# A change to a kernel

A Trainium2 kernel in Tile for eight cores. Each change is traced through the code before it is run; then its result is given, and at the end why.

## The inputs

From the reference program:

~~~python
kernel_name = 'mk_flamingo_gated_d1_seqx_r4_c527e0'
~~~

The reference program's inputs, by name, type and shape, before any split over the cores:

~~~text
x: bfloat16 [8, 112, 256]
ctx_1024: bfloat16 [8, 375, 256]
g_xattn: bfloat16 [1]
g_ffn: bfloat16 [1]
L0_xattn_gamma_x: bfloat16 [256]
L0_xattn_beta_x: bfloat16 [256]
L0_xattn_gamma_l: bfloat16 [256]
L0_xattn_beta_l: bfloat16 [256]
L0_xattn_Wq: bfloat16 [256, 512]
L0_xattn_Wkv: bfloat16 [256, 1024]
L0_xattn_Wo: bfloat16 [512, 256]
L0_ffn_Wg: bfloat16 [256, 8]
L0_ffn_W1: bfloat16 [8, 256, 1024]
L0_ffn_b1: bfloat16 [8, 1024]
L0_ffn_W2: bfloat16 [8, 1024, 256]
L0_ffn_b2: bfloat16 [8, 256]
~~~

## The kernel

This version passes the check below.

~~~python
import numpy as np
import ml_dtypes
import concourse.bass as bass
import concourse.tile as tile
from concourse import mybir
from concourse.libnrt import ArmIdentity, get_dma_mask_from_physical
BF = mybir.dt.bfloat16
F32 = mybir.dt.float32
ACT = mybir.ActivationFunctionType
ALU = mybir.AluOpType
AX = mybir.AxisListType
S, D, C, H, HD, INNER, NE, F = 112, 256, 375, 8, 64, 512, 8, 1024
T = C + S
KT = ((0, 128), (128, 128), (256, 119), (375, 112))
EPS = 1e-5
def input_shard_spec():
    cores = ("core_a", "core_b", "hbm")
    return {"x": (cores, None, None), "ctx_1024": (cores, None, None)}
def _consts():
    half = HD // 2
    inv = 1.0 / 10000.0 ** (np.arange(0, HD, 2, dtype=np.float32) / HD)
    th = np.arange(C, dtype=np.float32)[None, :] * inv[:, None]
    c, s = np.cos(th), np.sin(th)
    cos = np.ones((128, T), np.float32)
    cos[:, :C] = np.tile(c, (4, 1))
    sin = np.concatenate([s, -s, s, -s], axis=0)
    swap = np.zeros((128, 128), np.float32)
    for r in range(128):
        swap[r, r ^ half] = 1.0
    eye = np.eye(128, dtype=np.float32)
    return np.concatenate([eye, swap, cos, sin], axis=1).astype(ml_dtypes.bfloat16)
def kernel(tc, ins, outs):
    nc = tc.nc
    out = outs[0]
    v, a, g, pe, sp = nc.vector, nc.scalar, nc.gpsimd, nc.tensor, nc.sync
    cst_d = nc.inline_tensor(_consts(), name="cst")
    x_d = ins["x"][0]
    ctx_d = ins["ctx_1024"][0]
    wkv = ins["L0_xattn_Wkv"].rearrange("(k p) n -> p k n", p=128)
    from contextlib import ExitStack
    with ExitStack() as es:
        cp = es.enter_context(tc.tile_pool(name="cp", bufs=1))
        wp = es.enter_context(tc.tile_pool(name="wp", bufs=3))
        pp = es.enter_context(tc.tile_pool(name="pp", bufs=2, space=bass.MemoryType.PSUM))
        ctx = cp.tile([128, 3, D], BF, name="ctx")
        xin = cp.tile([128, D], BF, name="xin")
        idsw = cp.tile([128, 256], BF, name="idsw")
        cst = cp.tile([128, T + C], BF, name="cst")
        wk = cp.tile([128, 2, INNER], BF, name="wk")
        wv = cp.tile([128, 2, INNER], BF, name="wv")
        wq = cp.tile([128, 2, INNER], BF, name="wq")
        wo = cp.tile([128, 4, D], BF, name="wo")
        wg = cp.tile([128, 2, NE], BF, name="wg")
        gb = cp.tile([128, 8], BF, name="gb")
        vec = cp.tile([64, 128], BF, name="vec")
        gs = cp.tile([128, 2], BF, name="gs")
        b2 = cp.tile([NE, D], BF, name="b2")
        w1 = [cp.tile([128, 2, F], BF, name=f"w1_{e}") for e in range(NE)]
        w2 = [cp.tile([128, 8, D], BF, name=f"w2_{e}") for e in range(NE)]
        sp.dma_start(ctx[:, 0:2, :], ctx_d[0:256].rearrange("(t p) d -> p t d", p=128))
        a.dma_start(xin[0:S, :], x_d)
        sp.dma_start(ctx[0:119, 2, :], ctx_d[256:375])
        a.dma_start(idsw[:], cst_d[:, 0:256])
        for i, n in ((2, "gamma_l"), (3, "beta_l"), (0, "gamma_x"), (1, "beta_x")):
            g.dma_start(gb[:, 2 * i:2 * i + 2], ins["L0_xattn_" + n].rearrange("(k p) -> p k", p=128))
        sp.dma_start(wq[:], ins["L0_xattn_Wq"].rearrange("(k p) n -> p k n", p=128))
        sp.dma_start(wk[:], wkv[:, :, 0:INNER])
        sp.dma_start(cst[:], cst_d[:, 256:])
        sp.dma_start(wv[:], wkv[:, :, INNER:])
        sp.dma_start(gs[:, 0:1], ins["g_xattn"][:].partition_broadcast(128))
        sp.dma_start(gs[:, 1:2], ins["g_ffn"][:].partition_broadcast(128))
        sp.dma_start(wo[:], ins["L0_xattn_Wo"].rearrange("(k p) n -> p k n", p=128))
        sp.dma_start(vec[:], ins["L0_ffn_b1"].rearrange("e (j p) -> (e j) p", p=128))
        sp.dma_start(wg[:], ins["L0_ffn_Wg"].rearrange("(k p) n -> p k n", p=128))
        sp.dma_start(b2[:], ins["L0_ffn_b2"][:])
        for e in range(NE):
            sp.dma_start(w1[e][:], ins["L0_ffn_W1"][e].rearrange("(k p) n -> p k n", p=128))
            sp.dma_start(w2[e][:], ins["L0_ffn_W2"][e].rearrange("(k p) n -> p k n", p=128))
        order = es.enter_context(ExitStack())
        order.enter_context(tc.manual_schedule(engines={
            mybir.EngineType.PE, mybir.EngineType.Activation, mybir.EngineType.DVE, mybir.EngineType.Pool}))
        idn, swap = idsw[:, 0:128], idsw[:, 128:256]
        cos, sin = cst[:, 0:T], cst[:, T:T + C]
        warm = cp.tile([128, 512], BF, name="warm")
        v.memset(warm[:], 0.0)
        def dummy(n, cols, tag, bufs):
            wps = pp.tile([128, 512], F32, name="wps", tag=tag, bufs=bufs)
            for i in range(n):
                pe.matmul(wps[:, 0:cols], warm[:, 0:128], warm[:, 0:cols], start=True, stop=True)
        dummy(10, 512, "av", 1)
        mhalf = cp.tile([128, 4], F32, name="mhalf")
        v.memset(mhalf[:], -0.5)
        econst = cp.tile([128, 8], F32, name="econst")
        v.memset(econst[:], float(np.e))
        pw = cp.tile([128, 1], F32, name="pw")
        g.tensor_tensor(pw[:], econst[:, 0:1], mhalf[:, 0:1], ALU.pow)
        mv = cp.tile([128, 4, 2], F32, name="mv")
        v.memset(mv[:], 1.0)
        KP = 488
        xT = cp.tile([128, 2, KP], BF, name="xT")
        v.memset(xT[:, :, T:KP], 0.0)
        ps = [cp.tile([128, KP], BF, name=f"p_{h}") for h in range(H)]
        for h in range(H):
            v.memset(ps[h][:, T:KP], 0.0)
        v1 = [cp.tile([128, H, HD + 1], BF, name=f"v1_{t}") for t in range(4)]
        for t in range(4):
            v.memset(v1[t][:, :, HD:HD + 1], 1.0)
        var = cp.tile([128, 4], F32, name="var")
        rstd = cp.tile([128, 4], F32, name="rstd")
        nrm = [cp.tile([128, D], BF, name=f"nrm_{t}") for t in range(4)]
        srcs = [(xin[0:S, :], S), (ctx[:, 0, :], 128), (ctx[:, 1, :], 128), (ctx[0:119, 2, :], 119)]
        def stats(i):
            ap, n = srcs[i]
            st = wp.tile([128, 6], F32, name="st", bufs=4)
            v.bn_stats(st[0:n, :], ap)
            return st, n
        def aggr(i, st):
            v.bn_aggr(mv[0:st[1], i, :], st[0][0:st[1], :])
        def normalise(i):
            ap, n = srcs[i]
            v.tensor_scalar(nrm[i][0:n, :], ap, mv[0:n, i, 0:1], rstd[0:n, i:i + 1], ALU.subtract, ALU.mult)
        s1 = stats(1)
        s0 = stats(0)
        aggr(1, s1)
        aggr(0, s0)
        v.tensor_scalar(var[:, 0:1], mv[:, 0:1, 1], 1.0 + EPS, EPS * EPS, ALU.mult, ALU.add)
        v.tensor_scalar(var[:, 1:2], mv[:, 1:2, 1], EPS, None, ALU.add)
        g.tensor_tensor(rstd[:, 0:2], var[:, 0:2], mhalf[:, 0:2], ALU.pow)
        s2 = stats(2)
        s3 = stats(3)
        aggr(2, s2)
        aggr(3, s3)
        v.tensor_scalar(var[:, 2:4], mv[:, 2:4, 1], EPS, None, ALU.add)
        g.tensor_tensor(rstd[:, 2:4], var[:, 2:4], mhalf[:, 2:4], ALU.pow)
        normalise(0)
        normalise(1)
        gbf = cp.tile([128, 8], F32, name="gbf")
        v.tensor_copy(gbf[:], gb[:])
        tpl = pp.tile([128, 2, S], BF, name="tpl", tag="av", bufs=1)
        tpc = [pp.tile([128, C], BF, name="tpc", tag="pt") for k in range(2)]
        def transposed(i):
            ap, n = srcs[i]
            for k in range(2):
                dst = tpl[:, k, :] if i == 0 else tpc[k][:, (i - 1) * 128:(i - 1) * 128 + n]
                pe.transpose(dst, nrm[i][0:n, k * 128:(k + 1) * 128], idn[0:n, 0:n])
        transposed(0)
        transposed(1)
        v.tensor_scalar(xT[:, 0, C:T], tpl[:, 0, :], gbf[:, 4:5], gbf[:, 6:7], ALU.mult, ALU.add)
        a.activation(xT[:, 1, C:T], tpl[:, 1, :], ACT.Identity, bias=gbf[:, 7:8], scale=gbf[:, 5:6])
        normalise(2)
        normalise(3)
        qn = cp.tile([128, 4, S], BF, name="qn")
        qs = cp.tile([128, 4, S], BF, name="qs")
        qp = pp.tile([128, 4, S], F32, name="qp", tag="sr", bufs=4)
        for p in range(4):
            for k in range(2):
                pe.matmul(qp[:, p, :], wq[:, k, p * 128:(p + 1) * 128], xT[:, k, C:T], start=(k == 0), stop=(k == 1))
        transposed(2)
        transposed(3)
        v.tensor_scalar(xT[:, 0, 0:C], tpc[0][:], gbf[:, 0:1], gbf[:, 2:3], ALU.mult, ALU.add)
        a.activation(xT[:, 1, 0:C], tpc[1][:], ACT.Identity, bias=gbf[:, 3:4], scale=gbf[:, 1:2])
        a.activation(qn[:], qp[:], ACT.Copy, scale=HD ** -0.5)
        tg = cp.tile([128, 2], F32, name="tg")
        kA = [cp.tile([128, T], BF, name=f"kA_{p}") for p in range(4)]
        kB = [cp.tile([128, C], BF, name=f"kB_{p}") for p in range(4)]
        nm = [cp.tile([128, 1], F32, name=f"nm_{h}") for h in range(H)]
        oT = [cp.tile([128, S], BF, name=f"oT_{p}") for p in range(4)]
        kss = {}
        def kproj(p):
            kp = pp.tile([128, T], F32, name="kp", tag="kp", bufs=1)
            for k in range(2):
                pe.matmul(kp[:], wk[:, k, p * 128:(p + 1) * 128], xT[:, k, 0:T], start=(k == 0), stop=(k == 1))
            kss[p] = wp.tile([128, T], BF, name="ks", bufs=2)
            a.copy(kss[p][:], kp[:])
        def rotate(p, eng):
            v.tensor_tensor(kA[p][:], kss[p][:], cos, ALU.mult)
            eng.tensor_tensor(kB[p][:], kss[p][:, 0:C], sin, ALU.mult)
        srs = {}
        def scores(p):
            for r in range(2):
                srs[2 * p + r] = pp.tile([128, T], F32, name="sr", tag="sr", bufs=4)
            for r in range(2):
                pe.matmul(srs[2 * p + r][0:S, :], qn[r * 64:r * 64 + 64, p, :], kA[p][r * 64:r * 64 + 64, :], start=True, stop=False)
            for r in range(2):
                pe.matmul(srs[2 * p + r][0:S, 0:C], qs[r * 64:r * 64 + 64, p, :], kB[p][r * 64:r * 64 + 64, :], start=False, stop=True)
        def rowmax(h):
            v.tensor_reduce(nm[h][0:S], srs[h][0:S, :], AX.X, ALU.max, negate=True)
        def expo(h):
            a.activation(ps[h][0:S, 0:T], srs[h][0:S, :], ACT.Exp, bias=nm[h][0:S])
        vps = {}
        def vproj(t):
            vps[t] = pp.tile([128, INNER], F32, name="vp", tag="sr", bufs=4)
            for k in range(2):
                pe.matmul(vps[t][0:122, :], xT[:, k, t * 122:t * 122 + 122], wv[:, k, :], start=(k == 0), stop=(k == 1))
        def vevac(t):
            a.copy(v1[t][0:122, :, 0:HD], vps[t][0:122, :].rearrange("p (h c) -> p h c", c=HD))
        pts, pTs = {}, {}
        def ptrans(hs):
            pt = pp.tile([128, len(hs), 4, S], BF, name="pt", tag="pt")
            for i, h in enumerate(hs):
                for t in range(4):
                    pe.transpose(pt[0:122, i, t, :], ps[h][0:S, t * 122:(t + 1) * 122], idn[0:S, 0:S])
            pts[hs] = pt
        def pevac(hs):
            pT = wp.tile([128, len(hs), 4, S], BF, name="pT", bufs=4)
            v.tensor_copy(pT[0:122], pts[hs][0:122])
            for i, h in enumerate(hs):
                pTs[h] = pT[:, i]
        def attend(h, av, slot):
            for t in range(4):
                pe.matmul(av[0:S, slot, :], pTs[h][0:122, t, :], v1[t][0:122, h, :], start=(t == 0), stop=(t == 3))
        ons = {}
        def onorm(p0, n, av):
            rec = wp.tile([128, n, 1], F32, name="rec")
            v.reciprocal(rec[0:S], av[0:S, 0:n, HD:HD + 1])
            on = wp.tile([128, n, HD], BF, name="on")
            v.tensor_tensor(on[0:S], av[0:S, 0:n, 0:HD], rec[0:S].to_broadcast([S, n, HD]), ALU.mult)
            for j in range(n // 2):
                ons[p0 + j] = on[0:S, 2 * j:2 * j + 2, :].rearrange("p h c -> p (h c)")
        def otrans(p, eng):
            otp = pp.tile([128, S], BF, name="otp", tag="pt")
            pe.transpose(otp[:], ons[p], idn[0:S, 0:S])
            if eng is a:
                a.copy(oT[p][:], otp[:])
            else:
                v.tensor_copy(oT[p][:], otp[:])
        kproj(0)
        qsp = pp.tile([128, 4, S], F32, name="qsp", tag="sr", bufs=4)
        pe.matmul(qsp[:].rearrange("p a b -> p (a b)"), swap, qn[:].rearrange("p a b -> p (a b)"), start=True, stop=True)
        a.copy(qs[:], qsp[:])
        rotate(0, v)
        vproj(0)
        kproj(1)
        vproj(1)
        scores(0)
        rotate(1, g)
        vevac(0)
        vproj(2)
        rowmax(0)
        expo(0)
        rowmax(1)
        vevac(1)
        vproj(3)
        expo(1)
        kproj(2)
        rotate(2, g)
        vevac(2)
        scores(1)
        vevac(3)
        every = cp.tile([128, 8, D], BF, name="every")
        ptrans((0, 1))
        rowmax(2)
        expo(2)
        pevac((0, 1))
        rowmax(3)
        expo(3)
        kproj(3)
        rotate(3, g)
        g.memset(every[0:S], 0.0)
        av0 = pp.tile([128, 4, HD + 1], F32, name="av", tag="av", bufs=1)
        attend(0, av0, 0)
        attend(1, av0, 1)
        scores(2)
        ptrans((2, 3))
        rowmax(4)
        expo(4)
        pevac((2, 3))
        attend(2, av0, 2)
        attend(3, av0, 3)
        rowmax(5)
        expo(5)
        scores(3)
        onorm(0, 4, av0)
        ptrans((4,))
        rowmax(6)
        expo(6)
        pevac((4,))
        ptrans((5,))
        rowmax(7)
        expo(7)
        pevac((5,))
        av1 = pp.tile([128, 2, HD + 1], F32, name="av", tag="av", bufs=1)
        attend(4, av1, 0)
        ptrans((6,))
        attend(5, av1, 1)
        pevac((6,))
        onorm(2, 2, av1)
        av2 = pp.tile([128, 2, HD + 1], F32, name="av2", tag="kp", bufs=1)
        ptrans((7,))
        attend(6, av2, 0)
        pevac((7,))
        attend(7, av2, 1)
        otrans(0, a)
        otrans(1, a)
        otrans(2, a)
        a.activation(tg[:], gs[:], ACT.Tanh)
        onorm(3, 2, av2)
        wop = pp.tile([128, D], F32, name="wop", tag="sr", bufs=4)
        for k in range(3):
            pe.matmul(wop[0:S, :], oT[k][:], wo[:, k, :], start=(k == 0), stop=False)
        otrans(3, v)
        pe.matmul(wop[0:S, :], oT[3][:], wo[:, 3, :], start=False, stop=True)
        gl = cp.tile([128, 1], F32, name="gl")
        a.activation(gl[:], econst[:, 0:1], ACT.Gelu)
        x1 = cp.tile([128, D], F32, name="x1")
        v.scalar_tensor_tensor(x1[0:S, :], wop[0:S, :], tg[0:S, 0:1], xin[0:S, :], ALU.mult, ALU.add)
        vt_ps = pp.tile([128, 64], BF, name="vt_ps", tag="pt")
        pe.transpose(vt_ps[:], vec[:], idn[0:64, 0:64])
        vt = cp.tile([128, 64], F32, name="vt")
        a.copy(vt[:], vt_ps[:])
        st2 = cp.tile([128, 6], F32, name="st2")
        mv2 = cp.tile([128, 2], F32, name="mv2")
        va2 = cp.tile([128, 1], F32, name="va2")
        rs2 = cp.tile([128, 1], F32, name="rs2")
        v.bn_stats(st2[0:S], x1[0:S, :])
        v.bn_aggr(mv2[0:S], st2[0:S])
        v.tensor_scalar(va2[0:S], mv2[0:S, 1:2], EPS, None, ALU.add)
        dummy(18, 256, "av", 1)
        g.tensor_tensor(rs2[0:S], va2[0:S], mhalf[0:S, 0:1], ALU.pow)
        xn2 = cp.tile([128, D], BF, name="xn2")
        v.tensor_scalar(xn2[0:S, :], x1[0:S, :], mv2[0:S, 0:1], rs2[0:S], ALU.subtract, ALU.mult)
        xt_ps = pp.tile([128, 2, S], BF, name="xt_ps", tag="pt")
        for k in range(2):
            pe.transpose(xt_ps[:, k, :], xn2[0:S, k * 128:(k + 1) * 128], idn[0:S, 0:S])
        xnT = cp.tile([128, 2, S], BF, name="xnT")
        v.tensor_copy(xnT[:], xt_ps[:])
        lg = pp.tile([128, NE], F32, name="lg", tag="pt")
        for k in range(2):
            pe.matmul(lg[0:S, :], xnT[:, k, :], wg[:, k, :], start=(k == 0), stop=(k == 1))
        yb = cp.tile([128, D], BF, name="yb")
        hts = {}
        def layer1(e):
            hts[e] = wp.tile([128, 8, S], BF, name="hT", bufs=4)
            hb = wp.tile([128, 8, S], BF, name="hb", bufs=3)
            for jj in range(2):
                hp = pp.tile([128, 4, S], F32, name="hp", tag="sr", bufs=4)
                for j4 in range(4):
                    j = jj * 4 + j4
                    for k in range(2):
                        pe.matmul(hp[:, j4, :], w1[e][:, k, j * 128:(j + 1) * 128], xnT[:, k, :], start=(k == 0), stop=(k == 1))
                c = e * 8 + jj * 4
                v.tensor_tensor(hb[:, jj * 4:jj * 4 + 4, :], hp[:], vt[:, c:c + 4].unsqueeze(2).to_broadcast([128, 4, S]), ALU.add)
            a.activation(hts[e][:], hb[:], ACT.Gelu)
        def layer2(e):
            yp = pp.tile([128, D], F32, name="yp", tag="pt")
            for j in range(8):
                pe.matmul(yp[0:S, :], hts[e][:, j, :], w2[e][:, j, :], start=(j == 0), stop=(j == 7))
            dst = yb if e == NE - 1 else acc
            v.scalar_tensor_tensor(dst[0:S, :], yp[0:S, :], P[0:S, e:e + 1], acc[0:S, :], ALU.mult, ALU.add)
        layer1(0)
        top = cp.tile([128, 8], F32, name="top")
        v.max(top[0:S, :], lg[0:S, :])
        mask = cp.tile([128, NE], F32, name="mask")
        v.tensor_scalar(mask[0:S], lg[0:S, :], top[0:S, 1:2], None, ALU.is_ge)
        ld = cp.tile([128, NE], F32, name="ld")
        v.tensor_scalar(ld[0:S], lg[0:S, :], top[0:S, 0:1], None, ALU.subtract)
        ex = cp.tile([128, NE], F32, name="ex")
        g.tensor_tensor(ex[0:S], econst[0:S], ld[0:S], ALU.pow)
        pk = cp.tile([128, NE], F32, name="pk")
        ssum = cp.tile([128, 2], F32, name="ssum")
        v.tensor_tensor(pk[0:S], ex[0:S], mask[0:S], ALU.mult)
        v.tensor_reduce(ssum[0:S, 0:1], ex[0:S], AX.X, ALU.add)
        v.tensor_reduce(ssum[0:S, 1:2], pk[0:S], AX.X, ALU.add)
        den = cp.tile([128, 1], F32, name="den")
        v.scalar_tensor_tensor(den[0:S], ssum[0:S, 0:1], 1e-9, ssum[0:S, 1:2], ALU.mult, ALU.add)
        v.reciprocal(den[0:S], den[0:S])
        P = cp.tile([128, NE], F32, name="P")
        v.tensor_scalar(P[0:S], pk[0:S], den[0:S], tg[0:S, 1:2], ALU.mult, ALU.mult)
        Pb = cp.tile([128, NE], BF, name="Pb")
        v.tensor_copy(Pb[0:S], P[0:S])
        layer1(1)
        ptp = pp.tile([NE, S], BF, name="ptp", tag="pt")
        pe.transpose(ptp[:], Pb[0:S, :], idn[0:S, 0:S])
        PT = cp.tile([NE, S], BF, name="PT")
        v.tensor_copy(PT[:], ptp[:])
        b2p = pp.tile([128, D], F32, name="b2p", tag="kp", bufs=1)
        pe.matmul(b2p[0:S, :], PT[:], b2[:], start=True, stop=True)
        acc = cp.tile([128, D], F32, name="acc")
        v.tensor_tensor(acc[0:S, :], b2p[0:S, :], x1[0:S, :], ALU.add)
        layer2(0)
        for e in range(2, NE):
            layer1(e)
            if e < NE - 1:
                layer2(e - 1)
        layer2(NE - 2)
        layer2(NE - 1)
        order.close()
        n_eng = 8
        with tc.collective(replica_groups=[list(range(8))], shared_outs=[every[0:S]], sems=1) as cc:
            (recv,) = cc.sems
            for arm in tc.SwitchCoreId([mybir.EngineType.Pool], n=128):
                me = arm.logical % 8
                chip = int(arm) - int(arm) % 8
                root = next(k for k in range(chip, chip + 8) if ArmIdentity(k, n=128).logical == arm.logical - me)
                if me == 0:
                    cc.wait_entry_barrier(synchronizes=[every[0:S]])
                    cc.wait_inc(recv, 7 * n_eng, acquire=[every[0:S]])
                else:
                    mask = get_dma_mask_from_physical(int(arm), root)
                    bits = [b for b in range(16) if mask >> b & 1][:n_eng]
                    assert len(bits) == n_eng
                    pa = ArmIdentity(root, n=128).pa
                    cc.remote_dma(every[0:S, me, :], yb[0:S], remote_sem=recv, pid=pa.pnc, routing_id=pa.rid,
                                  dma_engine_mask=sum(1 << b for b in bits))
        sp.dma_start(out[0], yb[0:S])
        sp.dma_start(out[1:8].rearrange("r p f -> p r f"), every[0:S, 1:8, :])
~~~

## The check

Each version is built for the chip and then run in the instruction-level simulator with its race detector on. The run must end, and the outputs must be finite and agree with the reference within bounds. A version can fail by a data race, a semaphore race, a deadlock, NaN or inf, wrong values, a read of memory that it has not written, or a refusal by the build. The simulator fills memory that was never written with NaN and refuses most reads of bytes that still belong to an earlier tile. Tile gives a tile its slot at its first write; tiles of one tag take their slots in the order in which the code first writes them, while other ready work may be reordered; a deadlock over slots is found when the kernel is built.

## Change 1, to the kernel above

~~~diff
--- before.py
+++ after.py
@@ -24,11 +24,8 @@
     cos = np.ones((128, T), np.float32)
     cos[:, :C] = np.tile(c, (4, 1))
     sin = np.concatenate([s, -s, s, -s], axis=0)
-    swap = np.zeros((128, 128), np.float32)
-    for r in range(128):
-        swap[r, r ^ half] = 1.0
     eye = np.eye(128, dtype=np.float32)
-    return np.concatenate([eye, swap, cos, sin], axis=1).astype(ml_dtypes.bfloat16)
+    return np.concatenate([eye, cos, sin], axis=1).astype(ml_dtypes.bfloat16)
 def kernel(tc, ins, outs):
     nc = tc.nc
     out = outs[0]
@@ -44,7 +41,7 @@
         pp = es.enter_context(tc.tile_pool(name="pp", bufs=2, space=bass.MemoryType.PSUM))
         ctx = cp.tile([128, 3, D], BF, name="ctx")
         xin = cp.tile([128, D], BF, name="xin")
-        idsw = cp.tile([128, 256], BF, name="idsw")
+        idsw = cp.tile([128, 128], BF, name="idsw")
         cst = cp.tile([128, T + C], BF, name="cst")
         wk = cp.tile([128, 2, INNER], BF, name="wk")
         wv = cp.tile([128, 2, INNER], BF, name="wv")
@@ -60,12 +57,12 @@
         sp.dma_start(ctx[:, 0:2, :], ctx_d[0:256].rearrange("(t p) d -> p t d", p=128))
         a.dma_start(xin[0:S, :], x_d)
         sp.dma_start(ctx[0:119, 2, :], ctx_d[256:375])
-        a.dma_start(idsw[:], cst_d[:, 0:256])
-        for i, n in ((2, "gamma_l"), (3, "beta_l"), (0, "gamma_x"), (1, "beta_x")):
-            g.dma_start(gb[:, 2 * i:2 * i + 2], ins["L0_xattn_" + n].rearrange("(k p) -> p k", p=128))
+        for i, n, eng in ((2, "gamma_l", g), (3, "beta_l", g), (0, "gamma_x", a), (1, "beta_x", a)):
+            eng.dma_start(gb[:, 2 * i:2 * i + 2], ins["L0_xattn_" + n].rearrange("(k p) -> p k", p=128))
+        sp.dma_start(idsw[:], cst_d[:, 0:128])
         sp.dma_start(wq[:], ins["L0_xattn_Wq"].rearrange("(k p) n -> p k n", p=128))
         sp.dma_start(wk[:], wkv[:, :, 0:INNER])
-        sp.dma_start(cst[:], cst_d[:, 256:])
+        sp.dma_start(cst[:], cst_d[:, 128:])
         sp.dma_start(wv[:], wkv[:, :, INNER:])
         sp.dma_start(gs[:, 0:1], ins["g_xattn"][:].partition_broadcast(128))
         sp.dma_start(gs[:, 1:2], ins["g_ffn"][:].partition_broadcast(128))
@@ -79,7 +76,7 @@
         order = es.enter_context(ExitStack())
         order.enter_context(tc.manual_schedule(engines={
             mybir.EngineType.PE, mybir.EngineType.Activation, mybir.EngineType.DVE, mybir.EngineType.Pool}))
-        idn, swap = idsw[:, 0:128], idsw[:, 128:256]
+        idn = idsw[:]
         cos, sin = cst[:, 0:T], cst[:, T:T + C]
         warm = cp.tile([128, 512], BF, name="warm")
         v.memset(warm[:], 0.0)
@@ -88,12 +85,10 @@
             for i in range(n):
                 pe.matmul(wps[:, 0:cols], warm[:, 0:128], warm[:, 0:cols], start=True, stop=True)
         dummy(10, 512, "av", 1)
-        mhalf = cp.tile([128, 4], F32, name="mhalf")
-        v.memset(mhalf[:], -0.5)
-        econst = cp.tile([128, 8], F32, name="econst")
-        v.memset(econst[:], float(np.e))
+        one = cp.tile([128, 1], F32, name="one")
+        v.memset(one[:], 1.0)
         pw = cp.tile([128, 1], F32, name="pw")
-        g.tensor_tensor(pw[:], econst[:, 0:1], mhalf[:, 0:1], ALU.pow)
+        g.tensor_scalar(pw[:], one[:], EPS, -0.5, ALU.add, ALU.pow)
         mv = cp.tile([128, 4, 2], F32, name="mv")
         v.memset(mv[:], 1.0)
         KP = 488
@@ -123,15 +118,14 @@
         s0 = stats(0)
         aggr(1, s1)
         aggr(0, s0)
-        v.tensor_scalar(var[:, 0:1], mv[:, 0:1, 1], 1.0 + EPS, EPS * EPS, ALU.mult, ALU.add)
-        v.tensor_scalar(var[:, 1:2], mv[:, 1:2, 1], EPS, None, ALU.add)
-        g.tensor_tensor(rstd[:, 0:2], var[:, 0:2], mhalf[:, 0:2], ALU.pow)
+        v.tensor_scalar(var[:, 0:1], mv[:, 0:1, 1], 1.0 + EPS, EPS * EPS - EPS, ALU.mult, ALU.add)
+        v.tensor_copy(var[:, 1:2], mv[:, 1:2, 1])
+        g.tensor_scalar(rstd[:, 0:2], var[:, 0:2], EPS, -0.5, ALU.add, ALU.pow)
         s2 = stats(2)
         s3 = stats(3)
         aggr(2, s2)
         aggr(3, s3)
-        v.tensor_scalar(var[:, 2:4], mv[:, 2:4, 1], EPS, None, ALU.add)
-        g.tensor_tensor(rstd[:, 2:4], var[:, 2:4], mhalf[:, 2:4], ALU.pow)
+        g.tensor_scalar(rstd[:, 2:4], mv[:, 2:4, 1], EPS, -0.5, ALU.add, ALU.pow)
         normalise(0)
         normalise(1)
         gbf = cp.tile([128, 8], F32, name="gbf")
@@ -149,6 +143,10 @@
         a.activation(xT[:, 1, C:T], tpl[:, 1, :], ACT.Identity, bias=gbf[:, 7:8], scale=gbf[:, 5:6])
         normalise(2)
         normalise(3)
+        wqs = cp.tile([128, 16, HD], BF, name="wqs")
+        wqv = wq.rearrange("p k (h c) -> p (k h) c", c=HD)
+        g.tensor_copy(wqs[:, :, 0:32], wqv[:, :, 32:64])
+        g.tensor_copy(wqs[:, :, 32:64], wqv[:, :, 0:32])
         qn = cp.tile([128, 4, S], BF, name="qn")
         qs = cp.tile([128, 4, S], BF, name="qs")
         qp = pp.tile([128, 4, S], F32, name="qp", tag="sr", bufs=4)
@@ -157,17 +155,24 @@
                 pe.matmul(qp[:, p, :], wq[:, k, p * 128:(p + 1) * 128], xT[:, k, C:T], start=(k == 0), stop=(k == 1))
         transposed(2)
         transposed(3)
+        dummy(4, 256, "kp", 1)
+        qsp = pp.tile([128, 4, S], F32, name="qsp", tag="sr", bufs=4)
+        for p in range(4):
+            for k in range(2):
+                pe.matmul(qsp[:, p, :], wqs[:, k * 8 + 2 * p:k * 8 + 2 * p + 2, :].rearrange("p h c -> p (h c)"), xT[:, k, C:T], start=(k == 0), stop=(k == 1))
         v.tensor_scalar(xT[:, 0, 0:C], tpc[0][:], gbf[:, 0:1], gbf[:, 2:3], ALU.mult, ALU.add)
         a.activation(xT[:, 1, 0:C], tpc[1][:], ACT.Identity, bias=gbf[:, 3:4], scale=gbf[:, 1:2])
         a.activation(qn[:], qp[:], ACT.Copy, scale=HD ** -0.5)
+        v.tensor_scalar(qs[:], qsp[:], HD ** -0.5, None, ALU.mult)
+        dummy(4, 256, "kp", 1)
         tg = cp.tile([128, 2], F32, name="tg")
         kA = [cp.tile([128, T], BF, name=f"kA_{p}") for p in range(4)]
         kB = [cp.tile([128, C], BF, name=f"kB_{p}") for p in range(4)]
         nm = [cp.tile([128, 1], F32, name=f"nm_{h}") for h in range(H)]
         oT = [cp.tile([128, S], BF, name=f"oT_{p}") for p in range(4)]
         kss = {}
-        def kproj(p):
-            kp = pp.tile([128, T], F32, name="kp", tag="kp", bufs=1)
+        def kproj(p, tag="kp"):
+            kp = pp.tile([128, T], F32, name="kp", tag=tag, bufs=1)
             for k in range(2):
                 pe.matmul(kp[:], wk[:, k, p * 128:(p + 1) * 128], xT[:, k, 0:T], start=(k == 0), stop=(k == 1))
             kss[p] = wp.tile([128, T], BF, name="ks", bufs=2)
@@ -225,75 +230,70 @@
             else:
                 v.tensor_copy(oT[p][:], otp[:])
         kproj(0)
-        qsp = pp.tile([128, 4, S], F32, name="qsp", tag="sr", bufs=4)
-        pe.matmul(qsp[:].rearrange("p a b -> p (a b)"), swap, qn[:].rearrange("p a b -> p (a b)"), start=True, stop=True)
-        a.copy(qs[:], qsp[:])
+        kproj(1, "av")
         rotate(0, v)
+        rotate(1, g)
         vproj(0)
-        kproj(1)
+        scores(0)
         vproj(1)
-        scores(0)
-        rotate(1, g)
+        rowmax(0)
+        rowmax(1)
         vevac(0)
-        vproj(2)
-        rowmax(0)
+        kproj(2)
         expo(0)
-        rowmax(1)
+        scores(1)
+        expo(1)
         vevac(1)
-        vproj(3)
-        expo(1)
-        kproj(2)
         rotate(2, g)
-        vevac(2)
-        scores(1)
-        vevac(3)
-        every = cp.tile([128, 8, D], BF, name="every")
         ptrans((0, 1))
         rowmax(2)
+        vproj(2)
+        vproj(3)
         expo(2)
+        kproj(3)
         pevac((0, 1))
+        vevac(2)
+        rotate(3, g)
         rowmax(3)
         expo(3)
-        kproj(3)
-        rotate(3, g)
+        vevac(3)
+        scores(2)
+        every = cp.tile([128, 8, D], BF, name="every")
         g.memset(every[0:S], 0.0)
         av0 = pp.tile([128, 4, HD + 1], F32, name="av", tag="av", bufs=1)
         attend(0, av0, 0)
         attend(1, av0, 1)
-        scores(2)
-        ptrans((2, 3))
         rowmax(4)
         expo(4)
-        pevac((2, 3))
-        attend(2, av0, 2)
-        attend(3, av0, 3)
+        ptrans((2, 3))
         rowmax(5)
         expo(5)
         scores(3)
-        onorm(0, 4, av0)
-        ptrans((4,))
+        pevac((2, 3))
         rowmax(6)
         expo(6)
-        pevac((4,))
-        ptrans((5,))
+        attend(2, av0, 2)
+        attend(3, av0, 3)
+        ptrans((4, 5))
         rowmax(7)
         expo(7)
-        pevac((5,))
-        av1 = pp.tile([128, 2, HD + 1], F32, name="av", tag="av", bufs=1)
+        pevac((4, 5))
+        onorm(0, 4, av0)
+        ptrans((6,))
+        av1 = pp.tile([128, 2, HD + 1], F32, name="av1", tag="kp", bufs=1)
         attend(4, av1, 0)
-        ptrans((6,))
         attend(5, av1, 1)
         pevac((6,))
+        ptrans((7,))
         onorm(2, 2, av1)
-        av2 = pp.tile([128, 2, HD + 1], F32, name="av2", tag="kp", bufs=1)
-        ptrans((7,))
+        a.activation(tg[:], gs[:], ACT.Tanh)
+        pevac((7,))
+        av2 = pp.tile([128, 2, HD + 1], F32, name="av2", tag="av", bufs=1)
         attend(6, av2, 0)
-        pevac((7,))
+        otrans(0, a)
         attend(7, av2, 1)
-        otrans(0, a)
         otrans(1, a)
         otrans(2, a)
-        a.activation(tg[:], gs[:], ACT.Tanh)
         onorm(3, 2, av2)
         wop = pp.tile([128, D], F32, name="wop", tag="sr", bufs=4)
         for k in range(3):
@@ -301,7 +301,7 @@
         otrans(3, v)
         pe.matmul(wop[0:S, :], oT[3][:], wo[:, 3, :], start=False, stop=True)
         gl = cp.tile([128, 1], F32, name="gl")
-        a.activation(gl[:], econst[:, 0:1], ACT.Gelu)
+        a.activation(gl[:], one[:], ACT.Gelu)
         x1 = cp.tile([128, D], F32, name="x1")
         v.scalar_tensor_tensor(x1[0:S, :], wop[0:S, :], tg[0:S, 0:1], xin[0:S, :], ALU.mult, ALU.add)
         vt_ps = pp.tile([128, 64], BF, name="vt_ps", tag="pt")
@@ -310,13 +310,11 @@
         a.copy(vt[:], vt_ps[:])
         st2 = cp.tile([128, 6], F32, name="st2")
         mv2 = cp.tile([128, 2], F32, name="mv2")
-        va2 = cp.tile([128, 1], F32, name="va2")
         rs2 = cp.tile([128, 1], F32, name="rs2")
         v.bn_stats(st2[0:S], x1[0:S, :])
         v.bn_aggr(mv2[0:S], st2[0:S])
-        v.tensor_scalar(va2[0:S], mv2[0:S, 1:2], EPS, None, ALU.add)
-        dummy(18, 256, "av", 1)
-        g.tensor_tensor(rs2[0:S], va2[0:S], mhalf[0:S, 0:1], ALU.pow)
+        dummy(10, 256, "av", 1)
+        g.tensor_scalar(rs2[0:S], mv2[0:S, 1:2], EPS, -0.5, ALU.add, ALU.pow)
         xn2 = cp.tile([128, D], BF, name="xn2")
         v.tensor_scalar(xn2[0:S, :], x1[0:S, :], mv2[0:S, 0:1], rs2[0:S], ALU.subtract, ALU.mult)
         xt_ps = pp.tile([128, 2, S], BF, name="xt_ps", tag="pt")
@@ -347,15 +345,20 @@
                 pe.matmul(yp[0:S, :], hts[e][:, j, :], w2[e][:, j, :], start=(j == 0), stop=(j == 7))
             dst = yb if e == NE - 1 else acc
             v.scalar_tensor_tensor(dst[0:S, :], yp[0:S, :], P[0:S, e:e + 1], acc[0:S, :], ALU.mult, ALU.add)
-        layer1(0)
         top = cp.tile([128, 8], F32, name="top")
         v.max(top[0:S, :], lg[0:S, :])
         mask = cp.tile([128, NE], F32, name="mask")
         v.tensor_scalar(mask[0:S], lg[0:S, :], top[0:S, 1:2], None, ALU.is_ge)
         ld = cp.tile([128, NE], F32, name="ld")
         v.tensor_scalar(ld[0:S], lg[0:S, :], top[0:S, 0:1], None, ALU.subtract)
+        th = cp.tile([128, NE], F32, name="th")
+        a.activation(th[0:S], ld[0:S], ACT.Tanh, scale=0.5)
+        layer1(0)
+        om = cp.tile([128, NE], F32, name="om")
+        v.tensor_scalar(om[0:S], th[0:S], -1.0, 1.0, ALU.mult, ALU.add)
+        v.reciprocal(om[0:S], om[0:S])
         ex = cp.tile([128, NE], F32, name="ex")
-        g.tensor_tensor(ex[0:S], econst[0:S], ld[0:S], ALU.pow)
+        v.scalar_tensor_tensor(ex[0:S], th[0:S], 1.0, om[0:S], ALU.add, ALU.mult)
         pk = cp.tile([128, NE], F32, name="pk")
         ssum = cp.tile([128, 2], F32, name="ssum")
         v.tensor_tensor(pk[0:S], ex[0:S], mask[0:S], ALU.mult)
@@ -377,11 +380,11 @@
         pe.matmul(b2p[0:S, :], PT[:], b2[:], start=True, stop=True)
         acc = cp.tile([128, D], F32, name="acc")
         v.tensor_tensor(acc[0:S, :], b2p[0:S, :], x1[0:S, :], ALU.add)
+        layer1(2)
         layer2(0)
-        for e in range(2, NE):
+        for e in range(3, NE):
             layer1(e)
-            if e < NE - 1:
-                layer2(e - 1)
+            layer2(e - 2)
         layer2(NE - 2)
         layer2(NE - 1)
         order.close()
~~~

### Trace

1. The diff in order.
 - `_consts` drops `swap`; `cst_d` becomes [128, 128+487+375], and `idsw` becomes [128,128].
 - `idsw` moves to the SP queue. The `gb` loads are split between Pool and ACT. `cst` loads from column 128, and `idn = idsw[:]`.
 - `mhalf` and `econst` go and `one` arrives. The powers become Pool `tensor_scalar` with add then pow; `va2` goes.
 - New `wqs` [128,16,64] is filled by two Pool copies. `qsp` (tag sr) comes from eight matmuls, and `qs` from DVE. Two dummies use tag kp.
 - `kproj` takes a tag, and `kproj(1,"av")` uses it. The attention order changes: av1 uses tag kp, av2 tag av, and heads 4 and 5 share one `ptrans`.
 - The dummy count becomes 10. `ex` comes from tanh through `th` and `om`. `layer2` lags `layer1` by two.

2. Constants. `cst_d[:, 128:]` has 487+375 = 862 columns, equal to `T + C`. `cos` takes 0:487 and `sin` 487:862 as before. `idn[0:n,0:n]` lies inside 128 columns. No remaining line names `swap`, `mhalf`, `econst` or `va2`. `gl` reads `one[:]`, which `v.memset` writes. The `gb` column pairs 4:6, 6:8, 0:2 and 2:4 are disjoint and cover all eight columns, so the two issuing queues do not overlap.

3. Powers. Is the epsilon counted wrongly? For column 0, `var` = v(1+EPS) + EPS² − EPS, and Pool adds EPS, giving v(1+EPS)+EPS² as before. Column 1 copies v and Pool adds EPS. Columns 2:4 read `mv[:, 2:4, 1]` directly. `mv` is memset to 1.0 on 128 partitions, so row 119 and up of i=3, and rows 112 and up of i=0, hold positive values. The unused `var[:, 2:4]` is never read. All Pool operands are fp32 in SBUF, which keeps clear of Pool's lack of PSUM access. The old pow already ran on Pool; the scalar form's support is not printed.

4. Does `wqs` give the same swap? Old: qs[r] = qn[r ^ 32] within each 64-row head. New: `wqv` flattens (k,h) to k*8+h, stride 64, legal since `wq` rows run k*512 + h*64. The halves 0:32 and 32:64 are exchanged for all 16 groups. For p=0,k=0 the stationary operand is groups 0:2; for p=1,k=1 it is 10:12; for p=3,k=1 it is 14:16. Each is 128 contiguous columns holding heads 2p and 2p+1. Every byte of `wqs` is written before PE reads, under a dependency that Tile tracks. `qs` carries the HD**-0.5 factor explicitly, as `qn` does. The eight matmuls make four groups in one bank, 4*112*4 = 1792 bytes, each closed before the next start, so the next start clears only bits that are no longer needed.

5. Tag sr, four slots. First writes: qp, qsp, vp0, sr0, sr1, vp1, sr2, sr3, vp2, vp3, sr4, sr5, sr6, sr7, wop, then the hp tiles of `layer1`. ACT order: qn, ks0, ks1, vevac0, ks2, expo0, expo1, vevac1, expo2, ks3, vevac2, expo3, vevac3, expo4. DVE order: qs, rotate0, kA1, rowmax0, rowmax1, kA2, rowmax2, pevac01, kA3, rowmax3, rowmax4.
 - sr1 needs qp free: qn, earlier on ACT. vp1 needs qsp free: qs.
 - sr2 needs vevac0. sr3 needs expo0, which stands behind ks2; `kproj(2)` precedes `scores(1)` on PE, so ks2 can run.
 - vp2 needs expo1 and vp3 needs vevac1; both depend only on earlier PE work.
 - sr4 needs expo2; sr5 can use the slot of vp2 or sr3. expo3 stands behind ks3 and vevac2, whose matmuls precede `scores(2)`.
 - sr6 and sr7 need two further releases among vevac2, expo3 and vevac3, none of which waits on `scores(3)`. wop follows expo4.
 No cycle appears.

6. Tags kp and av, one slot each. kp: dummy, dummy, kp0, kp2, kp3, av1, b2p. kp2 waits for ks0, which is earlier; kp3 for ks2; av1 for ks3. b2p waits for `onorm(2,2,av1)`. av: dummy, tpl, kp1, av0, av2, dummy. kp1 waits for the two tpl readers, both before `kproj(0)`; av0 for ks1; av2 for `onorm(0, 4, av0)`, which DVE issues before `pevac((6,))`. `onorm(2, 2, av1)` on DVE precedes `pevac((7,))`; it needs attend 4 and 5, which PE runs before `ptrans((7,))`. Closed.

7. The ks tag has two slots. Does `kproj(1)` before `rotate(0)` starve it? ks0 and ks1 fill both. ks2 on ACT waits for rotate0 on DVE, which needs only ks0 and `cst`. ks3 waits for rotate1's DVE and Pool reads, both placed before. Pool's order is the powers for `pw` and `rstd`, `wqs` copies, kB1, kB2, kB3, memset, the power for `rs2`, with no backward wait.

8. Tag pt, two slots: tpc0, tpc1, pt01, pt23, pt45, pt6, pt7, otp0 and so on. pt45 waits for pevac01, pt6 for pevac23, pt7 for pevac45. otp0 waits for pevac6 and otp1 for pevac7; otp2 needs the copy of otp0, placed on ACT after tanh. pt45 takes 2*4*112*2 = 1792 bytes, inside a bank. pT has four slots and five tiles; pT7 reuses pT01's, finished by attends 0 and 1. attend6 and attend7 have `otrans(0)` between them, in another bank, and attend6's group is already closed.

9. Are `v1` and `pTs` written before the attends? `attend(0)` reads all four `v1`; vevac3 is placed earlier on ACT. `attend(4)` and `attend(5)` follow `pevac((4, 5))`, and `pTs[4]`, `pTs[5]` come from indices 0 and 1. `ons[0..3]` exist before each otrans.

10. Tanh form. ex = (1+t)/(1−t) with t = tanh(ld/2) equals e^ld. ld ≤ 0, so 1−t lies in [1,2] and the reciprocal is finite; at the top ex = 1. Cancellation in 1+t costs an absolute error near 1e-7 plus table error, small beside the bf16 work. `th[0:S]` is written by ACT before DVE reads it.

11. Expert loop. `layer1(0)`, `layer1(1)`, `layer1(2)`, `layer2(0)`; e=3 gives layer1(3), layer2(1); e=5 gives layer1(5), layer2(3); e=7 gives layer1(7), layer2(5); then 6 and 7. Each expert is added once. At most hts e−2, e−1, e and one draining tile are live, in four slots. `acc` and `P` are written before `layer2(0)`. ACT computes `th` before the first Gelu and waits only on `ld`, which DVE now issues ahead of the layer1 adds, so that order has no loop either.

12. Forecast. The riskiest new access is the slot chain of `scores(1)` and `vproj(2)` through expo0, closed by `kproj(2)` standing before `scores(1)` on PE. The remaining doubt is builder acceptance of `wq.rearrange` on a tile and of the Pool scalar pow; the printed lines show no fault. A pass is expected.

Verdict before the run: it passes the check (chance of passing: 86 in 100).

### Result

The version was refused by the build.

~~~text
AssertionError: tensor_scalar on nc.gpsimd: op0=add and op1=pow must each be one of bypass, add, subtract, mult, max, min, is_equal, is_gt, is_ge, is_le, is_lt, the Pool engine's TENSOR_SCALAR op set (neuron-cc: NCC_IXCG966 "Instruction engine check failed (Pool)"; a bit-vector op pair is a Vector-engine-only form there, NCC_IBIR766). not_equal and the bit-vector ops run on nc.vector.tensor_scalar; divide, pow, mod and abs_max on neither engine's tensor_scalar
~~~

## Trying a fix

The message refuses a Pool `tensor_scalar` whose op0 is add and whose op1 is pow. The Pool set it lists contains add but not pow, and it says pow runs on neither engine's `tensor_scalar`, so moving the line to `v` would not help. The change set this off by turning four Pool `tensor_tensor` powers into `g.tensor_scalar(..., EPS, -0.5, ALU.add, ALU.pow)`: `pw`, `rstd[:, 0:2]`, `rstd[:, 2:4]` and `rs2`. The line for `pw` comes first; the other three carry the same pair. Step 3 and step 12 only left the form's support open. A repair has to supply the exponent as a tensor and add EPS beforehand. The passing kernel already builds `ALU.pow` on Pool's `tensor_tensor` that way, with `mhalf` and Vector adds.

~~~diff
--- before.py
+++ after.py
@@ -89,5 +89,7 @@
         v.memset(one[:], 1.0)
         pw = cp.tile([128, 1], F32, name="pw")
-        g.tensor_scalar(pw[:], one[:], EPS, -0.5, ALU.add, ALU.pow)
+        mhalf = cp.tile([128, 4], F32, name="mhalf")
+        v.memset(mhalf[:], -0.5)
+        g.tensor_tensor(pw[:], one[:], mhalf[:, 0:1], ALU.pow)
         mv = cp.tile([128, 4, 2], F32, name="mv")
         v.memset(mv[:], 1.0)
@@ -119,12 +121,13 @@
         aggr(1, s1)
         aggr(0, s0)
-        v.tensor_scalar(var[:, 0:1], mv[:, 0:1, 1], 1.0 + EPS, EPS * EPS - EPS, ALU.mult, ALU.add)
-        v.tensor_copy(var[:, 1:2], mv[:, 1:2, 1])
-        g.tensor_scalar(rstd[:, 0:2], var[:, 0:2], EPS, -0.5, ALU.add, ALU.pow)
+        v.tensor_scalar(var[:, 0:1], mv[:, 0:1, 1], 1.0 + EPS, EPS * EPS, ALU.mult, ALU.add)
+        v.tensor_scalar(var[:, 1:2], mv[:, 1:2, 1], EPS, None, ALU.add)
+        g.tensor_tensor(rstd[:, 0:2], var[:, 0:2], mhalf[:, 0:2], ALU.pow)
         s2 = stats(2)
         s3 = stats(3)
         aggr(2, s2)
         aggr(3, s3)
-        g.tensor_scalar(rstd[:, 2:4], mv[:, 2:4, 1], EPS, -0.5, ALU.add, ALU.pow)
+        v.tensor_scalar(var[:, 2:4], mv[:, 2:4, 1], EPS, None, ALU.add)
+        g.tensor_tensor(rstd[:, 2:4], var[:, 2:4], mhalf[:, 2:4], ALU.pow)
         normalise(0)
         normalise(1)
@@ -311,9 +314,11 @@
         st2 = cp.tile([128, 6], F32, name="st2")
         mv2 = cp.tile([128, 2], F32, name="mv2")
+        va2 = cp.tile([128, 1], F32, name="va2")
         rs2 = cp.tile([128, 1], F32, name="rs2")
         v.bn_stats(st2[0:S], x1[0:S, :])
         v.bn_aggr(mv2[0:S], st2[0:S])
+        v.tensor_scalar(va2[0:S], mv2[0:S, 1:2], EPS, None, ALU.add)
         dummy(10, 256, "av", 1)
-        g.tensor_scalar(rs2[0:S], mv2[0:S, 1:2], EPS, -0.5, ALU.add, ALU.pow)
+        g.tensor_tensor(rs2[0:S], va2[0:S], mhalf[0:S, 0:1], ALU.pow)
         xn2 = cp.tile([128, D], BF, name="xn2")
         v.tensor_scalar(xn2[0:S, :], x1[0:S, :], mv2[0:S, 0:1], rs2[0:S], ALU.subtract, ALU.mult)
~~~

All four powers return to the form that the passing kernel builds, and EPS is counted once in each real variance. `mhalf` and `va2` hold 20 bytes of data per partition. The added Vector instructions depend only on earlier Vector work, so they close no cycle. The refusal came before the later lines were built; it may hide another fault, chiefly `wq.rearrange` on a tile, the `wqs` copies or the new slot order. The slot chains recount as closed, so a pass is likely. Chance of passing: 84 in 100.

The patched version passed the check.

The run confirms that `tensor_tensor` with `ALU.pow` builds at the four places and that nothing it hid fails the check; the version was not run on a chip. The patch cures the refusal, giving up Pool's fused EPS add; Pool's `tensor_scalar` could still do the add alone. "EPS is counted once in each real variance" is false for column 0, which holds v(1+EPS)+EPS². "A repair has to supply the exponent as a tensor" is too strict: the message only bars pow from `tensor_scalar`, and the Trainium skill's page "ScalarE: Activation LUTs" gives a Vector reciprocal followed by a `Sqrt` ACTIVATE as another way to the same value. No hunk was tested alone.

## Why change 1 failed

The rule comes from the build's message: on Pool an ALU op is accepted per instruction form, and both ops of a `tensor_scalar` must be in that form's own set. Before the change each power was a `tensor_tensor` with its exponent held in `mhalf`, or its base in `econst`, and DVE added the epsilon terms, so no Pool `tensor_scalar` existed for the rule to refuse.

On a chip. The build refuses this version, so no program exists and nothing reaches a chip.

The trace in hindsight. Step 3 left the deciding point open. It recounted the epsilon correctly, then closed on "The old pow already ran on Pool; the scalar form's support is not printed." The old power was a `tensor_tensor`; the new one is a different instruction on that engine, and its op set was left unchecked. Step 12 named "the Pool scalar pow" as a remaining doubt, yet forecast a pass; that forecast is what the build proved false.

The code gave a sign: the earlier kernel kept `mhalf` and `econst` as tensors to feed the power through `tensor_tensor`, and did the EPS additions separately on DVE. That is a hint, not proof; the rule itself comes from the message.

The other doubt of step 12, `wq.rearrange` on a tile, came to nothing: the patched version keeps that line and passed, with the `wqs` copies, the slot orders and the tanh form. Step 3's remark that `var[:, 2:4]` is never read holds for the failing version; the patched version writes and reads it again.

Step 11 is loose in one phrase: `th` is not computed before the first Gelu, since `a.activation(gl[:], one[:], ACT.Gelu)` stands earlier on ACT. It comes before the first expert's Gelu, and the order still has no loop.

To carry over. When a change writes a `tensor_scalar` on Pool, check both of its ops against the Pool `tensor_scalar` set; `pow` being accepted in the one form does not show that the other takes it.
